# A change to a kernel

A Trainium2 kernel in raw Bass. Each change is traced through the code before it is run; then its result is given, and at the end why.

## The inputs

The reference program's inputs, by name, type and shape:

~~~text
x: float32 [32, 64, 512]
ctx_4096: float32 [32, 64, 512]
pos_BxS2: int32 [32, 64]
mask_BxSxS2_ik0: int32 [32, 64, 64]
L0_xattn_Wq: float32 [512, 4096]
L0_xattn_Wk: float32 [512, 1024]
L0_xattn_Wv: float32 [512, 1024]
L0_xattn_Wo: float32 [4096, 512]
L0_ffn_kernel: float32 [512, 512]
L0_ffn_bias: float32 [512]
~~~

## The kernel

This version passes the check below.

~~~python
from contextlib import ExitStack
import numpy as np
import concourse.bass as bass
from concourse import mybir
F32 = mybir.dt.float32
F32R = mybir.dt.float32r
BF16 = mybir.dt.bfloat16
FP16 = mybir.dt.float16
I32 = mybir.dt.int32
U32 = mybir.dt.uint32
U8 = mybir.dt.uint8
ALU = mybir.AluOpType
ACT = mybir.ActivationFunctionType
AX = mybir.AxisListType
HALVES = 2
GROUPS = 8
CHUNKS = 2
STEPS = HALVES * GROUPS * CHUNKS
PAIRS = 4 * STEPS
HALF = 8 * GROUPS
RAW = 4
WO_RING = 6
PROJ = 3
SCALE = float(1.0 / np.sqrt(np.float32(128.0)))
FIRST = -4
class Queue:
    def __init__(self, sem):
        self.sem, self.count, self.items = sem, 0, []
    def add(self, made, fn, *waits):
        self.items.append((fn, waits, made))
class Program:
    def __init__(self):
        self.at = {}
        self.prod = {}
    def done_by(self, queue, name):
        queue.count += 1
        assert name not in self.at, name
        self.at[name] = (queue.sem, queue.count)
    def issue(self, queue, eng):
        seen = {}
        for fn, waits, made in queue.items:
            for name in waits:
                if name is None:
                    continue
                sem, value = self.at[name]
                if seen.get(id(sem), 0) < value:
                    eng.wait_ge(sem, value)
                    seen[id(sem)] = value
            ins = fn(eng)
            if made is not None and ins is not None:
                ins.then_inc(queue.sem, 1)
def group_of(step):
    return (step // CHUNKS) % GROUPS
def build(nc, x, ctxT, pos, mask, wq, wk, wv, wo, fkT, fbias, table, eye, out):
    ctx = ExitStack()
    with ctx:
        def sb(name, shape, dt):
            return ctx.enter_context(nc.sbuf_tensor(name, shape, dt))
        def pb(name, shape):
            return ctx.enter_context(nc.psum_tensor(name, shape, F32))
        def sem(name):
            return ctx.enter_context(nc.semaphore(name))
        XH, XL = sb("XH", [128, 4, 1024], F32R), sb("XL", [128, 4, 1024], F32R)
        CH, CL = sb("CH", [128, 4, 1024], F32R), sb("CL", [128, 4, 1024], F32R)
        acc = sb("acc", [128, 8, 512], F32)
        COS, SIN = sb("COS", [128, 1024], F32), sb("SIN", [128, 1024], F32)
        qT = sb("qT", [128, 2, 8, 4, 64], F32)
        kT = sb("kT", [128, 2, 512], F32)
        VS, PS = sb("VS", [128, 2, 8, 256], F32R), sb("PS", [128, 2, 256], F32R)
        ROWS = slice(0, 64), slice(64, 128)
        QH, QL = sb("QH", [128, 4, 4, 128], F32R), sb("QL", [128, 4, 4, 128], F32R)
        KH, KL = sb("KH", [128, 4, 128], F32R), sb("KL", [128, 4, 128], F32R)
        UH, UL = sb("UH", [128, 4, 256], F32R), sb("UL", [128, 4, 256], F32R)
        OH, OL = sb("OH", [128, WO_RING, 512], F32R), sb("OL", [128, WO_RING, 512], F32R)
        raw = sb("raw", [128, RAW, 512], F32)
        AH, AL = sb("AH", [128, 2, 4, 128], F32R), sb("AL", [128, 2, 4, 128], F32R)
        t2 = sb("t2", [128, 512], F32)
        PL = sb("PL", [128, 256], F32R)
        sm = sb("sm", [128, 2, 256], F32)
        ident = sb("ident", [128, 128], F32)
        mk = sb("mk", [128, 8, 128], U8)
        W4 = sb("W4", [128, 4, 512], BF16)
        F = sb("F", [128, 1024], FP16)
        FH, FL = (F[:, 512 * i:512 * i + 512].rearrange("p (k t) -> p k t", k=4) for i in range(2))
        tiny = sb("tiny", [128, 76], F32)
        st6, mv0, ve0, rs0 = tiny[:, 0:6], tiny[:, 6:8], tiny[:, 8:9], tiny[:, 9:10]
        mhalf, neg = tiny[:, 10:11], tiny[:, 11:12]
        nmx, rsum, rinv = tiny[:, 12:16], tiny[:, 16:20], tiny[:, 20:24]
        idx = tiny[:, 28:44]
        amax, pw = tiny[:, 44:60], tiny[:, 60:76]
        proj = pb("proj", [128, PROJ, 512])
        pS = pb("pS", [128, 512])
        pT = pb("pT", [128, 512])
        pV = pb("pV", [128, 2, 512])
        pO = pb("pO", [128, 512])
        P = Program()
        pe, act, dve, pool, sp = (Queue(sem("s_" + n)) for n in ("pe", "act", "dve", "pool", "sp"))
        names = {id(pe): "pe"}
        def add(queue, made, fn, *waits):
            if made is not None:
                P.done_by(queue, made)
            queue.add(made, fn, *waits)
        def dma(queue, name, dst, src, slot_sem, count, *waits):
            P.at[name] = (slot_sem, count)
            P.prod[(id(queue), len(queue.items))] = [name]
            queue.add(None, lambda e: (e.dma_start(dst, src).then_inc(slot_sem, 16), None)[1], *waits)
        s_fk = sem("s_fk")
        s_eye, s_pos = sem("s_eye"), sem("s_pos")
        s_acc = [sem(f"s_acc{j}") for j in range(8)]
        s_out = [sem(f"s_out{j}") for j in range(8)]
        s_raw = [sem(f"s_raw{j}") for j in range(RAW)]
        s_cs = [sem(f"s_cs{j}") for j in range(8)]
        dma(sp, "POS", idx.bitcast(I32), pos, s_pos, 16)
        dma(sp, "X0", acc[:, 0, :], x[0], s_acc[0], 16)
        dma(sp, "EYE", ident[:, :], eye, s_eye, 16)
        for j in range(1, 4):
            dma(sp, f"X{j}", acc[:, j, :], x[j], s_acc[j], 16)
        add(dve, "MHALF", lambda e: e.memset(mhalf, -0.5))
        add(dve, "NEG", lambda e: e.memset(neg, -1.0e9))
        pf, pn = amax, pw
        add(dve, "IX1", lambda e: e.tensor_copy(pf, idx.bitcast(I32)), "POS")
        add(dve, "IX2", lambda e: e.tensor_scalar(pn, pf, 0.0, 512.0, ALU.is_lt, ALU.mult), "IX1")
        add(dve, "IX3", lambda e: e.tensor_tensor(pf, pf, pn, ALU.add), "IX2")
        add(dve, "IX4", lambda e: e.tensor_scalar(pn, pf, 0.0, 511.0, ALU.max, ALU.min), "IX3")
        add(dve, "IDX", lambda e: e.tensor_copy(idx.bitcast(U32), pn), "IX4")
        ring = {"n": 0, "free": [None] * RAW, "sem": [0] * RAW, "gather": [0] * 8}
        def hold(result=None):
            place = ring["n"] % RAW
            ring["n"] += 1
            free = ring["free"][place]
            assert free != "taken", "the ring comes round before the place is released"
            ring["free"][place] = result or "taken"
            return place, free
        def take(name, loads, result=None):
            place, free = hold(result)
            for i, (dst, src) in enumerate(loads(raw[:, place, :])):
                ring["sem"][place] += 16
                dma(sp, f"{name}.{i}" if i + 1 < len(loads(raw[:, place, :])) else name, dst, src,
                    s_raw[place], ring["sem"][place], free)
            return place
        def release(place, result):
            ring["free"][place] = result
        banks = {"n": 0, "free": [None] * PROJ}
        def bank():
            b = banks["n"] % PROJ
            banks["n"] += 1
            return b, banks["free"][b]
        def bank_free(b, result):
            banks["free"][b] = result
        t2_free = {"by": None}
        def split(name, hi, lo, src, view, free):
            place = take(name + ".raw", lambda r: [(view(r), src)])
            r = view(raw[:, place, :])
            add(act, name + ".hi", lambda e: e.copy(hi, r), name + ".raw", *free)
            add(pool, name, lambda e: e.tensor_tensor(lo, r, hi.bitcast(F32), ALU.subtract), name + ".hi")
            release(place, name)
        k4 = lambda r: r.rearrange("p (k d) -> p k d", k=4)
        def w_q(G, h):
            g = G % GROUPS
            split(f"WQ{G}.{h}", QH[:, h], QL[:, h], wq[4 * g + h], k4, [f"QP{4 * (2 * G - 1) + h}"] if G else [])
        def w_k(G):
            split(f"WK{G}", KH[:, :, :], KL[:, :, :], wk[G % GROUPS], k4, [f"KP{2 * G - 1}"] if G else [])
        def w_v(G):
            E = G - G % 2
            c = slice(128 * (G % 2), 128 * (G % 2) + 128)
            split(f"WV{G}", UH[:, :, c], UL[:, :, c], wv[G % GROUPS], k4, [f"VP{2 * E - 3}.3"] if E else [])
        def w_o(G, h):
            J = 4 * G + h
            r = J % WO_RING
            free = [f"OP{8 * ((J - WO_RING) // 4) + 7}"] if J >= WO_RING else []
            split(f"WO{G}.{h}", OH[:, r], OL[:, r], wo[4 * (G % GROUPS) + h], lambda v: v, free)
        def c_tile(s, t):
            T = 8 * (s // 16) + 4 * (s % 2) + t
            c = slice(512 * (s % 2) + 128 * t, 512 * (s % 2) + 128 * t + 128)
            free = [f"KP{s - 2}", f"VP{s - 4}.3"] if s >= 16 else []
            split(f"C{s}.{t}", CH[:, :, c], CL[:, :, c], ctxT[T], k4, free)
        def place_of(tag):
            if tag in ("LN0", "LN1", "LN2", "LN3"):
                T = int(tag[2:])
                return amax[:, 2 * T:2 * T + 2], amax[:, 8 + T:9 + T], amax[:, 12 + T:13 + T]
            return mv0, ve0, rs0
        def statistics(tag, src, factor, *waits):
            mv, ve, rs = place_of(tag)
            add(dve, tag + ".st", lambda e: e.bn_stats(st6, src), *waits)
            add(dve, tag + ".mv", lambda e: e.bn_aggr(mv, st6), tag + ".st")
            add(dve, tag + ".ve", lambda e: e.tensor_scalar(ve, mv[:, 1:2], 1e-5, 1.0 / factor ** 2, ALU.add, ALU.mult),
                tag + ".mv")
            add(pool, tag + ".rs", lambda e: e.tensor_tensor(rs, ve, mhalf, ALU.pow), tag + ".ve", "MHALF")
        def normalise(tag, dst, src, free):
            mv, ve, rs = place_of(tag)
            add(dve, tag + ".xn", lambda e: e.tensor_scalar(dst, src, mv[:, 0:1], rs, ALU.subtract, ALU.mult),
                tag + ".rs", free)
        def turn(tag, src, n, made_by):
            b, free = bank()
            def go(e):
                for k in range(n):
                    i = e.transpose(proj[:, b, 128 * k:128 * k + 128], src[:, 128 * k:128 * k + 128], ident[:, :])
                return i
            add(pe, tag, go, made_by, free, "EYE")
            return b, proj[:, b, 0:128 * n].rearrange("p (k t) -> p k t", k=n)
        def x_tile(s, t):
            j = 4 * (s % 2) + t
            T = 8 * (s // 16) + j
            if s < 16:
                src, here = acc[:, j, :], f"X{T}"
                place, free = hold(f"XT{T}")
            else:
                place, free = take(f"XR{T}", lambda r: [(r, x[T])], f"XT{T}"), None
                src, here = raw[:, place, :], f"XR{T}"
            dst = raw[:, place, :]
            statistics(f"LN{T}", src, 1.0, here)
            yield
            normalise(f"LN{T}", dst, src, free)
            yield
            b, v = turn(f"XT{T}", dst, 4, f"LN{T}.xn")
            c = slice(128 * j, 128 * j + 128)
            free = [f"QP{4 * (s - 2) + 3}"] if s >= 16 else []
            add(act, f"XH{T}", lambda e: e.copy(XH[:, :, c], v), f"XT{T}", *free)
            add(dve, f"XL{T}", lambda e: e.tensor_tensor(XL[:, :, c], v, XH[:, :, c].bitcast(F32), ALU.subtract),
                f"XH{T}")
            bank_free(b, f"XL{T}")
            yield
        def gather(T):
            if T < 8:
                place, free = T % RAW, None
                dst = qT[:, 1].rearrange("p a h t -> p (a h t)")[:, 256 * T:256 * T + 256]
            else:
                place, free = hold(f"CT{T}")
                dst = raw[:, place, 0:256]
            ring["gather"][T % 8] += 16
            s_g = s_cs[T % 8]
            P.at[f"CS{T}"] = (s_g, ring["gather"][T % 8])
            P.prod[(id(pool), len(pool.items))] = [f"CS{T}"]
            pool.add(None, lambda e: (e.indirect_dma_start(
                out=dst, out_offset=None, in_=table,
                in_offset=bass.IndirectOffsetOnAxis(ap=idx[:, T:T + 1].bitcast(U32), axis=0)
            ).then_inc(s_g, 16), None)[1], free, "IDX")
            gathered[T] = place, dst
        gathered = {}
        def rope_tile(s, t):
            j = 4 * (s % 2) + t
            T = 8 * (s // 16) + j
            place, src = gathered[T]
            b, v = turn(f"CT{T}", src, 2, f"CS{T}")
            c = slice(128 * j, 128 * j + 128)
            free = [f"QR{4 * (s - 2) + 3}.t", f"KR{s - 2}.t"] if s >= 16 else []
            add(act, f"COS{T}", lambda e: e.copy(COS[:, c], v[:, 0, :]), f"CT{T}", *free)
            add(act, f"SIN{T}", lambda e: e.copy(SIN[:, c], v[:, 1, :]), f"CT{T}")
            bank_free(b, f"SIN{T}")
        def mask_pair(half, j):
            m = HALF * half + j
            p = 8 * half + j
            place = take(f"MR{m}", lambda r: [
                (r[64 * i:64 * i + 64, 0:128].rearrange("q (b k) -> q b k", b=2).bitcast(I32),
                 mask[2 * p:2 * p + 2].rearrange("b q k -> q b k")) for i in range(2)])
            free = [f"SM{m - 8}"] if half else []
            add(dve, f"MK{m}", lambda e: e.tensor_scalar(mk[:, j, :], raw[:, place, 0:128].bitcast(I32), 0.0, None,
                                                         ALU.is_equal), f"MR{m}", *free)
            release(place, f"MK{m}")
        def three(e, dst, left, right, first=True, last=True):
            n = len(left)
            for k in range(n):
                (lh, ll), (rh, rl) = left[k], right[k]
                e.matmul(dst, lh, rh, start=first and k == 0, stop=False)
                e.matmul(dst, lh, rl, start=False, stop=False)
                i = e.matmul(dst, ll, rh, start=False, stop=last and k == n - 1)
            return i
        def rotate(tag, b, dst, j0, free):
            c = slice(512 * j0, 512 * j0 + 512)
            src = proj[:, b, :]
            add(dve, tag + ".c", lambda e: e.tensor_tensor(
                dst, src.rearrange("p (a t) -> p a t", t=64), COS[:, c].rearrange("p (a t) -> p a t", t=64), ALU.mult),
                *free)
            add(dve, None, lambda e: e.tensor_tensor(t2[0:64, :], src[64:128], SIN[64:128, c], ALU.mult),
                t2_free["by"])
            add(dve, tag + ".t", lambda e: e.tensor_tensor(t2[64:128, :], src[0:64], SIN[0:64, c], ALU.mult))
            bank_free(b, tag + ".t")
            add(pool, tag, lambda e: e.tensor_tensor(
                dst, dst, t2[:, :].rearrange("p (a t) -> p a t", t=64), ALU.add), tag + ".c", tag + ".t")
            t2_free["by"] = tag
        def tiles(s):
            return [8 * (s // 16) + 4 * (s % 2) + t for t in range(4)]
        def project_q(n):
            s, h = n // 4, n % 4
            G = s // 2
            b, free = bank()
            c = slice(512 * (s % 2), 512 * (s % 2) + 512)
            waits = [f"WQ{G}.{h}", free] + ([f"XL{T}" for T in tiles(s)] if h == 0 and s % 16 < 2 else [])
            add(pe, f"QP{n}", lambda e: three(e, proj[:, b, :], [(QH[:, h, k], QL[:, h, k]) for k in range(4)],
                                              [(XH[:, k, c], XL[:, k, c]) for k in range(4)]), *waits)
            need = [f"QP{n}"] + ([f"QK{4 * (s - 2) + 3}"] if s >= 2 else [])
            need += [f"SIN{T}" for T in tiles(s)] if h == 0 and s % 16 < 2 else []
            need += ["CT7"] if s == 1 else []
            rotate(f"QR{n}", b, qT[:, s % 2, :, h, :], s % 2, need)
        def project_k(s):
            G = s // 2
            b, free = bank()
            c = slice(512 * (s % 2), 512 * (s % 2) + 512)
            waits = [f"WK{G}", free] + ([f"C{s}.{t}" for t in range(4)] if s % 16 < 2 else [])
            add(pe, f"KP{s}", lambda e: three(e, proj[:, b, :], [(KH[:, k], KL[:, k]) for k in range(4)],
                                              [(CH[:, k, c], CL[:, k, c]) for k in range(4)]), *waits)
            need = [f"KP{s}"] + ([f"QK{4 * (s - 2) + 3}"] if s >= 2 else [])
            rotate(f"KR{s}", b, kT[:, s % 2, :].rearrange("p (a t) -> p a t", t=64), s % 2, need)
        def project_v(s, t):
            G = s // 2
            b, free = bank()
            j = 4 * (s % 2) + t
            c = slice(128 * j, 128 * j + 128)
            waits = [f"WV{G}", f"WV{G + 1}", f"C{s - s % 16 + s % 2}.{t}", free]
            add(pe, f"VP{s}.{t}", lambda e: three(e, proj[:, b, 0:256], [(CH[:, k, c], CL[:, k, c]) for k in range(4)],
                                                  [(UH[:, k, :], UL[:, k, :]) for k in range(4)]), *waits)
            free = [f"PV{4 * (s - 2) + t}"] if s >= 2 else []
            for i in range(2):
                add(act, f"VH{s}.{t}.{i}", lambda e, i=i: e.copy(VS[ROWS[i], i, j, :], proj[ROWS[i], b, 0:256]),
                    f"VP{s}.{t}", *free)
            for i in range(2):
                add(dve, f"VL{s}.{t}" if i else None, lambda e, i=i: e.tensor_tensor(
                    VS[ROWS[1 - i], i, j, :], proj[ROWS[i], b, 0:256], VS[ROWS[i], i, j, :].bitcast(F32),
                    ALU.subtract), f"VH{s}.{t}.{i}")
            bank_free(b, f"VL{s}.{t}")
        def scores(m):
            s, p = m // 4, m % 4
            def go(e):
                for hp in range(2):
                    for b in range(2):
                        i = e.matmul(pS[:, 128 * hp + 64 * b:128 * hp + 64 * b + 64],
                                     qT[:, s % 2, 2 * p + b, 2 * hp:2 * hp + 2, :].rearrange("p h t -> p (h t)"),
                                     kT[:, s % 2, 128 * p + 64 * b:128 * p + 64 * b + 64], start=True, stop=True)
                return i
            add(pe, f"QK{m}", go, f"QR{4 * s + 3}", f"KR{s}", f"SC{m - 1}" if m else None)
            v = sm[:, m % 2, :]
            add(act, f"SC{m}", lambda e: e.mul(v, pS[:, 0:256], SCALE), f"QK{m}", f"PT{m - 2}" if m >= 2 else None)
        def soft_max(m):
            v = sm[:, m % 2, :]
            v4 = v.rearrange("p (a k) -> p a k", a=4)
            j = m % 8
            add(dve, f"SM{m}", lambda e: e.copy_predicated(
                v.rearrange("p (h k) -> p h k", h=2), mk[:, j:j + 1, :].broadcast_to([128, 2, 128]),
                neg.unsqueeze(2).broadcast_to([128, 2, 128])), f"SC{m}", "NEG", f"MK{m - m % HALF + j}")
            add(dve, f"MX{m}", lambda e: e.tensor_reduce(nmx, v4, AX.X, ALU.max, negate=True), f"SM{m}")
            add(dve, f"SU{m}", lambda e: e.tensor_tensor(v4, v4, nmx.unsqueeze(2).broadcast_to([128, 4, 64]), ALU.add),
                f"MX{m}")
        def exponent(m):
            v = sm[:, m % 2, :]
            add(act, f"EX{m}", lambda e: e.activation(v, v, ACT.Exp), f"SU{m}")
        def divide(m):
            v4 = sm[:, m % 2, :].rearrange("p (a k) -> p a k", a=4)
            add(dve, f"RS{m}", lambda e: e.tensor_reduce(rsum, v4, AX.X, ALU.add), f"EX{m}")
            add(dve, f"RI{m}", lambda e: e.reciprocal(rinv, rsum), f"RS{m}")
            add(dve, f"PN{m}", lambda e: e.tensor_tensor(v4, v4, rinv.unsqueeze(2).broadcast_to([128, 4, 64]),
                                                         ALU.mult), f"RI{m}")
        def turn_p(m):
            def go(e):
                for hp in range(2):
                    i = e.transpose(pT[:, 128 * hp:128 * hp + 128], sm[:, m % 2, 128 * hp:128 * hp + 128], ident[:, :])
                return i
            add(pe, f"PT{m}", go, f"PN{m}", *([f"PL{m - 1}", f"PX{m - 1}"] if m else []))
        def turned_p(m):
            for i in range(2):
                add(act, f"PH{m}.{i}", lambda e, i=i: e.copy(PS[ROWS[i], i, :], pT[ROWS[i], 0:256]), f"PT{m}",
                    f"PV{m - 1}" if m else None)
        def turned_px(m):
            for i in range(2):
                add(act, f"PX{m}" if i else None, lambda e, i=i: e.copy(
                    PS[ROWS[1 - i], i, :], PS[ROWS[i], i, :].bitcast(F32)), f"PH{m}.{i}")
        def turned_pl(m):
            for i in range(2):
                add(dve, f"PL{m}" if i else None, lambda e, i=i: e.tensor_tensor(
                    PL[ROWS[i], :], pT[ROWS[i], 0:256], PS[ROWS[i], i, :].bitcast(F32),
                    ALU.subtract), f"PH{m}.{i}")
        def values(m):
            s, p = m // 4, m % 4
            G = s // 2
            j = 4 * (s % 2) + p
            c = slice(128 * (G % 2), 128 * (G % 2) + 128)
            sv = s - 2 * (G % 2)
            def go(e):
                for b in range(2):
                    r = ROWS[b]
                    e.matmul(pV[:, b, 0:256], VS[:, b, j, c], PS[:, b, :], start=True, stop=False)
                    i = e.matmul(pV[:, b, 0:256], VS[r, b, j, c], PL[r, :], start=False, stop=True)
                return i
            add(pe, f"PV{m}", go, f"PL{m}", f"PX{m}", f"VL{sv}.{p}", f"AL{m - 1}" if m else None)
        def attended(m):
            d = AH[:, m % 2].rearrange("p h (b t) -> p b h t", b=2)
            v = pV[:, :, 0:256].rearrange("p b (h t) -> p b h t", h=4)
            add(act, f"AH{m}", lambda e: e.copy(d, v), f"PV{m}", f"OP{m - 2}" if m >= 2 else None)
        def attended_l(m):
            d = AH[:, m % 2].rearrange("p h (b t) -> p b h t", b=2).bitcast(F32)
            o = AL[:, m % 2].rearrange("p h (b t) -> p b h t", b=2)
            v = pV[:, :, 0:256].rearrange("p b (h t) -> p b h t", h=4)
            add(dve, f"AL{m}", lambda e: e.tensor_tensor(o, v, d, ALU.subtract), f"AH{m}")
        def project_o(m):
            G = m // 8
            rs_ = [(4 * G + h) % WO_RING for h in range(4)]
            if m % 8 == 0:
                for h in range(4):
                    add(pe, f"OP{m}" if h == 3 else None, lambda e, h=h: three(
                        e, pO[:, :], [(AH[:, m % 2, h], AL[:, m % 2, h])], [(OH[:, rs_[h]], OL[:, rs_[h]])],
                        h == 0, h == 3), f"AL{m}", f"WO{G}.{h}", f"AC{m - 1}" if m else None)
            else:
                add(pe, f"OP{m}", lambda e: three(e, pO[:, :], [(AH[:, m % 2, h], AL[:, m % 2, h]) for h in range(4)],
                                                  [(OH[:, r], OL[:, r]) for r in rs_]), f"AL{m}", f"AC{m - 1}")
        def accumulate(m):
            j = m % 8
            T = 8 * (m // HALF) + j
            first = m % HALF < 8
            add(dve, f"AC{m}", lambda e: e.tensor_tensor(acc[:, j, :], pO[:, :], acc[:, j, :], ALU.add), f"OP{m}",
                f"X{T}" if first else f"AC{m - 8}", f"LN{T}.xn" if first and T < 8 else None)
        def ffn_tile(m):
            j = m % 8
            place, free = hold(f"FT{m}")
            dst = raw[:, place, :]
            statistics(f"LF{m}", acc[:, j, :], 1024.0, f"AC{m}")
            yield
            normalise(f"LF{m}", dst, acc[:, j, :], free)
            yield
            b, v = turn(f"FT{m}", dst, 4, f"LF{m}.xn")
            prev = m - 1 if m % 8 else m - HALF + 7
            add(act, f"FH{m}", lambda e: e.copy(FH[:, :, :], v), f"FT{m}", f"FM{prev}" if prev >= 56 else "Q7.T")
            add(dve, f"FL{m}", lambda e: e.tensor_tensor(FL[:, :, :], v, FH[:, :, :], ALU.subtract), f"FH{m}")
            bank_free(b, f"FL{m}")
            yield
        def ffn(m):
            j = m % 8
            T = 8 * (m // HALF) + j
            b, free = bank()
            def go(e):
                for k in range(4):
                    e.matmul(proj[:, b, :], FH[:, k], W4[:, k], start=k == 0, stop=False)
                    i = e.matmul(proj[:, b, :], FL[:, k], W4[:, k], start=False, stop=k == 3)
                return i
            add(pe, f"FM{m}", go, f"FL{m}", free, *[f"W4.{i}" for i in range(8)])
            place = take(f"FC{m}", lambda r: [(r, fbias)])
            add(pool, f"FB{m}", lambda e: e.tensor_tensor(acc[:, j, :], acc[:, j, :], raw[:, place, :], ALU.add),
                f"LF{m}.xn", f"FC{m}")
            release(place, f"FB{m}")
            add(dve, f"FA{m}", lambda e: e.tensor_tensor(acc[:, j, :], proj[:, b, :], acc[:, j, :], ALU.add), f"FM{m}", f"FB{m}")
            bank_free(b, f"FA{m}")
            dma(sp, f"OUT{T}", out[T], acc[:, j, :], s_out[j], 16 * (m // HALF + 1), f"FA{m}")
        A, B = (F[:, 512 * i:512 * i + 512].bitcast(F32) for i in range(2))
        last_quant = {"by": None, "load": None}
        def quantise(i):
            b3 = lambda a: a.rearrange("p (b k) -> p b k", k=32)
            A3, B3, AI = b3(A), b3(B), A.bitcast(I32)
            bc = lambda a: a.unsqueeze(2).broadcast_to([128, 8, 32])
            t = f"Q{i}."
            src, c = fkT[i // 2][:, 256 * (i % 2):256 * (i % 2) + 256], slice(128 * (i // 2), 128 * (i // 2) + 128)
            g, p = amax[:, 0:8], pw[:, 0:8]
            pi, gi = p.bitcast(I32), g.bitcast(I32)
            steps = [
                lambda e: e.tensor_reduce(g, A3, AX.X, ALU.max, apply_absolute_value=True),
                lambda e: e.tensor_scalar(g, g, 1e-30, None, ALU.max),
                lambda e: e.tensor_scalar(pi, gi, 0x7F800000, None, ALU.bitwise_and),
                lambda e: e.scalar_tensor_tensor(g, p, 1.5, g, ALU.mult, ALU.is_lt),
                lambda e: e.tensor_scalar(g, g, 0.25, 0.25, ALU.mult, ALU.add),
                lambda e: e.tensor_tensor(p, p, g, ALU.mult),
                lambda e: e.tensor_scalar(gi, pi, -1.0, float(0x7F000000), ALU.mult, ALU.add),
                lambda e: e.tensor_tensor(A3, A3, bc(g), ALU.mult),
                lambda e: e.tensor_scalar(AI, AI, 0x7FFFFFFF, None, ALU.bitwise_and),
                lambda e: e.tensor_scalar(B, A, 5.0, 2.0, ALU.is_gt, ALU.mult),
                lambda e: e.scalar_tensor_tensor(B, A, 3.5, B, ALU.is_gt, ALU.add),
                lambda e: e.scalar_tensor_tensor(B, A, 2.5, B, ALU.is_gt, ALU.add),
                lambda e: e.tensor_scalar(B, B, 2.0, None, ALU.mult),
                lambda e: e.scalar_tensor_tensor(B, A, 1.75, B, ALU.is_gt, ALU.add),
                lambda e: e.scalar_tensor_tensor(B, A, 1.25, B, ALU.is_gt, ALU.add),
                lambda e: e.scalar_tensor_tensor(B, A, 0.75, B, ALU.is_gt, ALU.add),
                lambda e: e.scalar_tensor_tensor(B, A, 0.25, B, ALU.is_gt, ALU.add),
                lambda e: e.tensor_scalar(p, p, 0.5 / 1024.0, None, ALU.mult),
                lambda e: e.tensor_tensor(A3, B3, bc(p), ALU.mult),
            ]
            dma(sp, f"FK{i}", A, src, s_fk, 16 * (i + 1), last_quant["load"])
            for n, fn in enumerate(steps):
                add(dve, f"{t}{n}", fn, f"{t}{n - 1}" if n else f"FK{i}", last_quant["by"] if n == 9 else None)
                if n > 7 or n in (0, 4):
                    yield
            place = take(f"FS{i}", lambda r: [(r[:, 0:256], src)])
            add(dve, t + "B", lambda e: e.scalar_tensor_tensor(
                B.bitcast(U32), raw[:, place, 0:256].bitcast(U32), 0x80000000, A.bitcast(U32),
                ALU.bitwise_and, ALU.bitwise_or), f"{t}18", f"FS{i}")
            release(place, t + "B")
            last_quant["load"] = t + "B"
            yield
            yield
            yield
            b, v = turn(t + "T", B, 2, t + "B")
            add(act, f"W4.{i}", lambda e: e.copy(W4[:, 2 * (i % 2):2 * (i % 2) + 2, c], v), t + "T")
            bank_free(b, f"W4.{i}")
            last_quant["by"] = t + "T"
            yield
        def load_x(half, j):
            T = 8 * half + j
            waits = [f"OUT{T - 8}"] if half else []
            dma(sp, f"X{T}", acc[:, j, :], x[T], s_acc[j], 16 * (half + 1), *waits)
        jobs = {}
        def at(slot, *job):
            jobs.setdefault(max(slot, FIRST), []).append(job)
        for G in range(HALVES * GROUPS):
            for h in range(0 if G else 1, 3):
                at(8 * G - 3 + h, w_q, G, h)
            at(8 * G - 1, w_k, G)
            at(8 * G + 1, w_q, G, 3)
            if G % 2 == 0:
                at(8 * G + 1, w_v, G)
                at(8 * G + 2, w_v, G + 1)
            at(8 * G + 3, w_o, G, 0)
            at(8 * G + 4, w_o, G, 1)
            at(8 * G + 8, w_o, G, 2)
            at(8 * G + 8, w_o, G, 3)
        for half in range(HALVES):
            s = 16 * half
            for t in range(4):
                at(4 * (s - 1) + t if half else (-2, -1, 0, 0)[t], c_tile, s, t)
                at(4 * s + t - (1 if half else 0) + (0 if half else 1), c_tile, s + 1, t)
            for j in range(8):
                at(4 * s + 1 + j if not half else 4 * s - 2 + j, mask_pair, half, j)
        end = PAIRS + 13
        weights = (None for i in range(8) for _ in quantise(i))
        first = [x_tile(0, t) for t in range(4)]
        for t in range(4):
            gather(t)
            next(first[t])
        for t in range(4):
            next(first[t])
        for t in range(4):
            next(first[t])
            if t == 0:
                w_q(0, 0)
        gather(4)
        for t in range(4):
            rope_tile(0, t)
        for n in range(FIRST, end):
            m = n - 5
            if 0 <= n - 9 < PAIRS:
                accumulate(n - 9)
            staged = []
            if 0 <= n - 10 < PAIRS and (n - 10) % HALF >= 56:
                staged.append(ffn_tile(n - 10))
            s = (n + 4) // 4
            if s % 16 < 2 and 0 < s < STEPS:
                staged.append(x_tile(s, (n + 4) % 4))
            if len(staged) == 1:
                next(staged[0])
            early = jobs.get(n, [])
            for job in [q for q in early if q[0] is w_o and q[2] >= 2]:
                job[0](*job[1:])
            if 0 <= n < PAIRS:
                project_q(n)
            if 0 <= m < PAIRS:
                scores(m)
                soft_max(m)
            for i, tile in enumerate(staged):
                if len(staged) > 1:
                    next(tile)
                next(tile)
            if 0 <= m - 1 < PAIRS:
                turn_p(m - 1)
                turned_p(m - 1)
                turned_pl(m - 1)
            if 0 <= m < PAIRS:
                exponent(m)
                divide(m)
            if 0 <= m - 1 < PAIRS:
                turned_px(m - 1)
            if 0 <= m - 2 < PAIRS:
                values(m - 2)
                attended(m - 2)
                attended_l(m - 2)
            for job in [q for q in early if not (q[0] is w_o and q[2] >= 2)]:
                job[0](*job[1:])
            s = (n + 4) // 4
            if s % 16 < 2 and 0 < s < STEPS:
                rope_tile(s, (n + 4) % 4)
            s = (n + 5) // 4
            if s % 16 < 2 and 0 < s < STEPS and 8 * (s // 16) + 4 * (s % 2) + (n + 5) % 4 != 4:
                gather(8 * (s // 16) + 4 * (s % 2) + (n + 5) % 4)
            if 0 <= n < PAIRS and n % 4 == 1:
                project_k(n // 4)
            s, t = (n - 3) // 4, (n - 3) % 4
            if 0 <= s < STEPS and group_of(s) % 2 == 0:
                project_v(s, t)
            if 0 <= n - 11 < PAIRS and (n - 11) % HALF >= 56:
                ffn(n - 11)
            for tile in staged:
                next(tile)
            if n >= 12:
                for _ in range(3):
                    next(weights, None)
            if 0 <= n - 8 < PAIRS:
                project_o(n - 8)
            if n == FIRST:
                for j in range(4, 8):
                    load_x(0, j)
            if 62 <= n - 7 < 70:
                load_x(1, n - 7 - 62)
        for T in (8 * (HALVES - 1) + j for j in range(8)):
            sp.add(None, lambda e: None, f"OUT{T}")
        block = ctx.enter_context(nc.Block())
        @block.sync
        def _(eng):
            P.issue(sp, eng)
        @block.tensor
        def _(eng):
            P.issue(pe, eng)
        @block.scalar
        def _(eng):
            P.issue(act, eng)
        @block.vector
        def _(eng):
            P.issue(dve, eng)
        @block.gpsimd
        def _(eng):
            P.issue(pool, eng)
def rope_table():
    inv = (np.float32(1.0) / np.float32(10000.0) ** (np.arange(0, 128, 2, dtype=np.float32) / np.float32(128)))
    f = np.arange(512, dtype=np.float32)[:, None] * inv.astype(np.float32)[None, :]
    c, s = np.cos(f), np.sin(f)
    return np.ascontiguousarray(np.concatenate([c, c, s, -s], axis=1).astype(np.float32))
def kernel(x, ctx_4096, pos_BxS2, mask_BxSxS2_ik0, L0_xattn_Wq, L0_xattn_Wk, L0_xattn_Wv, L0_xattn_Wo,
           L0_ffn_kernel, L0_ffn_bias):
    import concourse.bacc as _bacc
    from concourse.bass_utils import run_bass_kernel_spmd as _run
    nc = _bacc.Bacc("TRN2", target_bir_lowering=False, num_devices=1)
    c = np.ascontiguousarray
    wide = lambda w: c(np.asarray(w).reshape(4, 128, -1, 128).transpose(2, 1, 0, 3))
    arrays = {
        "x": c(np.asarray(x).reshape(16, 128, 512)),
        "ctxT": c(np.asarray(ctx_4096).reshape(16, 128, 4, 128).transpose(0, 3, 2, 1)),
        "pos": c(np.asarray(pos_BxS2).reshape(16, 128).T),
        "mask": c(np.asarray(mask_BxSxS2_ik0)),
        "wq": wide(L0_xattn_Wq),
        "wk": wide(L0_xattn_Wk),
        "wv": wide(L0_xattn_Wv),
        "wo": c(np.asarray(L0_xattn_Wo).reshape(32, 128, 512)),
        "fkT": c(np.asarray(L0_ffn_kernel).T.reshape(4, 128, 512)),
        "fbias": c(np.broadcast_to(np.asarray(L0_ffn_bias)[None, :], (128, 512))),
        "table": rope_table(),
        "eye": np.eye(128, dtype=np.float32),
    }
    aps = [nc.dram_tensor(n, a.shape, mybir.dt.from_np(a.dtype), kind="ExternalInput").ap() for n, a in arrays.items()]
    out = nc.dram_tensor("out", (16, 128, 512), F32, kind="ExternalOutput").ap()
    build(nc, *aps, out)
    r = _run(nc, [arrays], core_ids=[0])
    return np.asarray(r.results[0]["out"]).reshape(32, 64, 512)
~~~

## The check

Each version is built for the chip and then run in the instruction-level simulator with its race detector on. The run must end, and the outputs must be finite and agree with the reference within bounds. A version can fail by a data race, a semaphore race, a deadlock, NaN or inf, wrong values, a read of memory that it has not written, or a refusal by the build. The simulator fills memory that was never written with NaN and refuses most reads of bytes that still belong to an earlier tile.

## Change 1, to the kernel above

~~~diff
--- before.py
+++ after.py
@@ -148,11 +148,13 @@
         def bank_free(b, result):
             banks["free"][b] = result
         t2_free = {"by": None}
-        def split(name, hi, lo, src, view, free):
+        scores_free = {"by": None}
+        def split(name, hi, lo, src, view, free, on_dve=False):
             place = take(name + ".raw", lambda r: [(view(r), src)])
             r = view(raw[:, place, :])
             add(act, name + ".hi", lambda e: e.copy(hi, r), name + ".raw", *free)
-            add(pool, name, lambda e: e.tensor_tensor(lo, r, hi.bitcast(F32), ALU.subtract), name + ".hi")
+            add(dve if on_dve else pool, name, lambda e: e.tensor_tensor(lo, r, hi.bitcast(F32), ALU.subtract),
+                name + ".hi")
             release(place, name)
         k4 = lambda r: r.rearrange("p (k d) -> p k d", k=4)
         def w_q(G, h):
@@ -173,7 +175,7 @@
             T = 8 * (s // 16) + 4 * (s % 2) + t
             c = slice(512 * (s % 2) + 128 * t, 512 * (s % 2) + 128 * t + 128)
             free = [f"KP{s - 2}", f"VP{s - 4}.3"] if s >= 16 else []
-            split(f"C{s}.{t}", CH[:, :, c], CL[:, :, c], ctxT[T], k4, free)
+            split(f"C{s}.{t}", CH[:, :, c], CL[:, :, c], ctxT[T], k4, free, s < 2)
         def place_of(tag):
             if tag in ("LN0", "LN1", "LN2", "LN3"):
                 T = int(tag[2:])
@@ -203,11 +205,16 @@
             T = 8 * (s // 16) + j
             if s < 16:
                 src, here = acc[:, j, :], f"X{T}"
-                place, free = hold(f"XT{T}")
+                if T < 6:
+                    dst, free = (qT[:, 0] if T < 4 else qT[:, 1]).rearrange("p a h t -> p (a h t)"), None
+                    dst = dst[:, 512 * T:512 * T + 512] if T < 4 else dst[:, 512 * T - 1024:512 * T - 512]
+                else:
+                    place, free = hold(f"XT{T}")
+                    dst = raw[:, place, :]
             else:
                 place, free = take(f"XR{T}", lambda r: [(r, x[T])], f"XT{T}"), None
                 src, here = raw[:, place, :], f"XR{T}"
-            dst = raw[:, place, :]
+                dst = raw[:, place, :]
             statistics(f"LN{T}", src, 1.0, here)
             yield
             normalise(f"LN{T}", dst, src, free)
@@ -222,8 +229,9 @@
             yield
         def gather(T):
             if T < 8:
-                place, free = T % RAW, None
-                dst = qT[:, 1].rearrange("p a h t -> p (a h t)")[:, 256 * T:256 * T + 256]
+                place, free = None, None
+                dst = (sm[:, T] if T < 2 else t2[:, 256 * T - 512:256 * T - 256]) if T < 4 else (
+                    qT[:, 1].rearrange("p a h t -> p (a h t)")[:, 256 * T - 1024:256 * T - 768])
             else:
                 place, free = hold(f"CT{T}")
                 dst = raw[:, place, 0:256]
@@ -241,12 +249,18 @@
             j = 4 * (s % 2) + t
             T = 8 * (s // 16) + j
             place, src = gathered[T]
-            b, v = turn(f"CT{T}", src, 2, f"CS{T}")
+            where = (pS, pT, pO, pV[:, 0])[T] if T < 4 else pS
+            v = where[:, 256:512].rearrange("p (k t) -> p k t", k=2)
+            def go(e):
+                for k in range(2):
+                    i = e.transpose(v[:, k], src[:, 128 * k:128 * k + 128], ident[:, :])
+                return i
+            add(pe, f"CT{T}", go, f"CS{T}", scores_free["by"] if T >= 4 else None, "EYE")
             c = slice(128 * j, 128 * j + 128)
             free = [f"QR{4 * (s - 2) + 3}.t", f"KR{s - 2}.t"] if s >= 16 else []
             add(act, f"COS{T}", lambda e: e.copy(COS[:, c], v[:, 0, :]), f"CT{T}", *free)
             add(act, f"SIN{T}", lambda e: e.copy(SIN[:, c], v[:, 1, :]), f"CT{T}")
-            bank_free(b, f"SIN{T}")
+            scores_free["by"] = f"SIN{T}"
         def mask_pair(half, j):
             m = HALF * half + j
             p = 8 * half + j
@@ -290,7 +304,7 @@
                                               [(XH[:, k, c], XL[:, k, c]) for k in range(4)]), *waits)
             need = [f"QP{n}"] + ([f"QK{4 * (s - 2) + 3}"] if s >= 2 else [])
             need += [f"SIN{T}" for T in tiles(s)] if h == 0 and s % 16 < 2 else []
-            need += ["CT7"] if s == 1 else []
+            need += ["CT7", "XT5"] if s == 1 else ["XT3", "CT3"] if s == 0 else []
             rotate(f"QR{n}", b, qT[:, s % 2, :, h, :], s % 2, need)
         def project_k(s):
             G = s // 2
@@ -327,7 +341,8 @@
                                      qT[:, s % 2, 2 * p + b, 2 * hp:2 * hp + 2, :].rearrange("p h t -> p (h t)"),
                                      kT[:, s % 2, 128 * p + 64 * b:128 * p + 64 * b + 64], start=True, stop=True)
                 return i
-            add(pe, f"QK{m}", go, f"QR{4 * s + 3}", f"KR{s}", f"SC{m - 1}" if m else None)
+            add(pe, f"QK{m}", go, f"QR{4 * s + 3}", f"KR{s}", scores_free["by"])
+            scores_free["by"] = f"SC{m}"
             v = sm[:, m % 2, :]
             add(act, f"SC{m}", lambda e: e.mul(v, pS[:, 0:256], SCALE), f"QK{m}", f"PT{m - 2}" if m >= 2 else None)
         def soft_max(m):
@@ -394,10 +409,15 @@
             G = m // 8
             rs_ = [(4 * G + h) % WO_RING for h in range(4)]
             if m % 8 == 0:
+                def high(e, h):
+                    for a in (AH, AL):
+                        e.matmul(pO[:, :], a[:, m % 2, h], OH[:, rs_[h]], start=h == 0 and a is AH, stop=False)
+                def low(e, h):
+                    return e.matmul(pO[:, :], AH[:, m % 2, h], OL[:, rs_[h]], start=False, stop=h == 3)
                 for h in range(4):
-                    add(pe, f"OP{m}" if h == 3 else None, lambda e, h=h: three(
-                        e, pO[:, :], [(AH[:, m % 2, h], AL[:, m % 2, h])], [(OH[:, rs_[h]], OL[:, rs_[h]])],
-                        h == 0, h == 3), f"AL{m}", f"WO{G}.{h}", f"AC{m - 1}" if m else None)
+                    add(pe, None, lambda e, h=h: high(e, h), f"AL{m}", f"WO{G}.{h}.hi", f"AC{m - 1}" if m else None)
+                for h in range(4):
+                    add(pe, f"OP{m}" if h == 3 else None, lambda e, h=h: low(e, h), f"WO{G}.{h}")
             else:
                 add(pe, f"OP{m}", lambda e: three(e, pO[:, :], [(AH[:, m % 2, h], AL[:, m % 2, h]) for h in range(4)],
                                                   [(OH[:, r], OL[:, r]) for r in rs_]), f"AL{m}", f"AC{m - 1}")
@@ -409,11 +429,15 @@
                 f"X{T}" if first else f"AC{m - 8}", f"LN{T}.xn" if first and T < 8 else None)
         def ffn_tile(m):
             j = m % 8
-            place, free = hold(f"FT{m}")
-            dst = raw[:, place, :]
+            here, free = hold(f"FT{m}")
+            dst = raw[:, here, :]
             statistics(f"LF{m}", acc[:, j, :], 1024.0, f"AC{m}")
             yield
             normalise(f"LF{m}", dst, acc[:, j, :], free)
+            place = take(f"FC{m}", lambda r: [(r, fbias)])
+            add(pool, f"FB{m}", lambda e: e.tensor_tensor(acc[:, j, :], acc[:, j, :], raw[:, place, :], ALU.add),
+                f"LF{m}.xn", f"FC{m}")
+            release(place, f"FB{m}")
             yield
             b, v = turn(f"FT{m}", dst, 4, f"LF{m}.xn")
             prev = m - 1 if m % 8 else m - HALF + 7
@@ -431,10 +455,6 @@
                     i = e.matmul(proj[:, b, :], FL[:, k], W4[:, k], start=False, stop=k == 3)
                 return i
             add(pe, f"FM{m}", go, f"FL{m}", free, *[f"W4.{i}" for i in range(8)])
-            place = take(f"FC{m}", lambda r: [(r, fbias)])
-            add(pool, f"FB{m}", lambda e: e.tensor_tensor(acc[:, j, :], acc[:, j, :], raw[:, place, :], ALU.add),
-                f"LF{m}.xn", f"FC{m}")
-            release(place, f"FB{m}")
             add(dve, f"FA{m}", lambda e: e.tensor_tensor(acc[:, j, :], proj[:, b, :], acc[:, j, :], ALU.add), f"FM{m}", f"FB{m}")
             bank_free(b, f"FA{m}")
             dma(sp, f"OUT{T}", out[T], acc[:, j, :], s_out[j], 16 * (m // HALF + 1), f"FA{m}")
@@ -515,6 +535,8 @@
             for j in range(8):
                 at(4 * s + 1 + j if not half else 4 * s - 2 + j, mask_pair, half, j)
         end = PAIRS + 13
+        x_slots = {-2: 4, -1: 5, 0: 6, 1: 7}
+        x_slots.update({HALF - 4 + t: 8 + t for t in range(8)})
         weights = (None for i in range(8) for _ in quantise(i))
         first = [x_tile(0, t) for t in range(4)]
         for t in range(4):
@@ -526,7 +548,6 @@
             next(first[t])
             if t == 0:
                 w_q(0, 0)
-        gather(4)
         for t in range(4):
             rope_tile(0, t)
         for n in range(FIRST, end):
@@ -536,9 +557,9 @@
             staged = []
             if 0 <= n - 10 < PAIRS and (n - 10) % HALF >= 56:
                 staged.append(ffn_tile(n - 10))
-            s = (n + 4) // 4
-            if s % 16 < 2 and 0 < s < STEPS:
-                staged.append(x_tile(s, (n + 4) % 4))
+            if n in x_slots:
+                T = x_slots[n]
+                staged.append(x_tile(16 * (T // 8) + T % 8 // 4, T % 4))
             if len(staged) == 1:
                 next(staged[0])
             early = jobs.get(n, [])
@@ -568,26 +589,28 @@
                 attended_l(m - 2)
             for job in [q for q in early if not (q[0] is w_o and q[2] >= 2)]:
                 job[0](*job[1:])
+            if n < 0:
+                gather(n + 8)
+            s = (n + 6) // 4
+            if s % 16 < 2 and 1 < s < STEPS:
+                gather(8 * (s // 16) + 4 * (s % 2) + (n + 6) % 4)
             s = (n + 4) // 4
             if s % 16 < 2 and 0 < s < STEPS:
                 rope_tile(s, (n + 4) % 4)
-            s = (n + 5) // 4
-            if s % 16 < 2 and 0 < s < STEPS and 8 * (s // 16) + 4 * (s % 2) + (n + 5) % 4 != 4:
-                gather(8 * (s // 16) + 4 * (s % 2) + (n + 5) % 4)
             if 0 <= n < PAIRS and n % 4 == 1:
                 project_k(n // 4)
             s, t = (n - 3) // 4, (n - 3) % 4
             if 0 <= s < STEPS and group_of(s) % 2 == 0:
                 project_v(s, t)
-            if 0 <= n - 11 < PAIRS and (n - 11) % HALF >= 56:
-                ffn(n - 11)
-            for tile in staged:
-                next(tile)
             if n >= 12:
                 for _ in range(3):
                     next(weights, None)
+            if 0 <= n - 11 < PAIRS and (n - 11) % HALF >= 56:
+                ffn(n - 11)
             if 0 <= n - 8 < PAIRS:
                 project_o(n - 8)
+            for tile in staged:
+                next(tile)
             if n == FIRST:
                 for j in range(4, 8):
                     load_x(0, j)
~~~

### Trace

1. The hunks in order.
- `split` gains `on_dve`, and `c_tile` sets it for s < 2, so the `CL` subtract moves to DVE there.
- `x_tile` puts T < 6 in `qT` instead of the `raw` ring.
- `gather` puts T 0–3 in `sm` and `t2`, and T 4–7 in `qT[:, 1]`.
- `rope_tile` transposes into columns 256:512 of `pS`, `pT`, `pO`, `pV` and no longer takes a `proj` bank. `scores_free` chains `pS`.
- `project_q` waits on XT3/CT3 or CT7/XT5.
- `project_o` at m%8==0 becomes high and low passes.
- The `FC`/`FB` pair moves from `ffn` into `ffn_tile`.
- `x_slots` puts T4–7 at n = -2..1 and T8–15 at n = 60..67.
- Gathers for T8–15 run at n = 58..65, two trips before their `rope_tile`.
- The quantiser, `ffn`, `project_o` and the last staged `next` change order.

2. Do the new homes overlap? X tiles 0–3 fill the 2048 columns of `qT[:, 0]`. T4 and T5 take 1024:1536 and 1536:2048 of `qT[:, 1]`, and gathers 4–7 take 0:1024. These are disjoint. QR0.c waits on XT3 and CT3, and QR4.c waits on CT7 and XT5; CT7 is queued at n=3, before QR4. `t2` is first overwritten after QR0.c, which has seen CT3. `sm` is first overwritten by SC0, which waits for QK0, queued on PE behind CT0 and CT1; the Trainium skill says matmuls complete in program order. Each is ordered.

3. Is `pS` shared safely? CT4 waits for SIN3. Later CTs wait for the last SC, and the next QK waits for `scores_free`, then the SIN just queued. PE writes and ACT reads of the bank alternate. The Trainium skill calls for guarding by bank, and this chain does so.

4. `high` opens with `start=h == 0 and a is AH` and reads only `OH`, waiting for `WO{G}.{h}.hi`. `low` waits for `WO{G}.{h}` and stops at h=3. Only one start clears the bank, and the sum has the same three products. `high` returns None with `made` None, so no increment is lost. FB follows LF.xn, and FA waits for FB.

5. First trips of the ring: WQ0.0 takes place 0, WQ0.1 place 1, C0.0 place 2, WQ0.2 place 3, WK0 place 0, C0.1 place 1. At n=0: XT6 place 2, C0.2 place 3, C0.3 place 0. At n=1: XT7 place 1, WQ0.3 place 2 (waits XT6), WV0 place 3, C1.0 place 0, MR0 place 1 (waits XT7). XT7 sits behind QP1, CT5 and KP0 on PE. KP0 needs C0.0–C0.3, which DVE issues before MK0, so the start drains.

6. Now the half boundary, where a gather holds its place for two trips. Does the quantiser take places there? `quantise` yields 13 times in `steps` (0, 4, 8..18), then 3, then 1, which is 17. Eight runs give 136 yields, three per trip from n=12, ending at n=57. It takes none here. `ffn_tile` starts at n=66.

7. Ring order, numbered from the gather of T8:
- n=58: CT8 (0).
- n=59: WO7.0 (1), CT9 (2).
- n=60: XR8 (3), WO7.1 (4), C16.0 (5), CT10 (6).
- n=61: XR9 (7), WQ8.0 (8), C16.1 (9), CT11 (10).
- n=62: XR10 (11), WQ8.1 (12), C16.2 (13), MR64 (14), CT12 (15).
- n=63: XR11 (16), WQ8.2 (17), WK8 (18), then C tiles.

In slot 63, `at(4 * s + t - 1, c_tile, s + 1, t)` at t=0 inserts C17.0 before C16.3 arrives at t=3. So C17.0 is (19), C16.3 (20) and MR65 (21).

8. Number 6 shares a place with number 2, so gather 10 waits on Pool for CT9 of n=61. Is anything before CT9 on PE behind it? QP61, QK56, PT55 and PV54 need work of n=60 or earlier, or ACT work ahead of the jobs. It clears. Gather 11 waits for CT10. KR15 is behind it on Pool, and QR62's `t2` write is behind KR15, but PE reaches CT10 without QR62. It clears as well. MR64 (14) waits for CT11 (10). PE reaches CT11 through XT10, QP63, QK58, PT57 and PV56, and none of these needs DVE work behind MK64. It also clears.

9. C17.0 (19) shares a place with number 15, whose free name is CT12. Hence the SP load `C17.0.raw` waits for CT12. Where is CT12? `rope_tile(s, (n + 4) % 4)` gives s=17, t=0 at n=64, and it is queued on PE after `project_q(64)` of that trip.

10. What does QP64 wait for? n=64 gives s=16, h=0, so `[f"XL{T}" for T in tiles(s)]` names XL8..XL11. XL11 waits for XH11 on ACT. XH11 is queued by the last `next(tile)` of n=63, after that trip's jobs. ACT therefore meets `C17.0.hi` first, and that waits for `C17.0.raw`.

11. The circle is: C17.0.raw waits for CT12. CT12 is behind QP64 on PE. QP64 waits for XL11, XL11 for XH11, and XH11 is behind C17.0.hi on ACT, which waits for C17.0.raw. A second loop runs through DVE: XL11 is behind MK65, whose MR65 load is behind C17.0.raw on SP. The waits are `wait_ge` on in-order queues, so no timing avoids this. `hold` asserts only against "taken", and the place carries "CT12", so construction does not object.

12. Did the earlier order avoid it? There gather 12 came at n=63 after the jobs, so C17.0 could not inherit CT12. The extra trip of lead, `(n + 6) // 4`, creates the edge.

13. Weighing: the new buffer homes, the `pS` sharing and the split output product show no race or bad value. The cycle at n = 63/64 holds on every schedule, before the second half can be projected. The forecast is a deadlock with SP, ACT and PE waiting on one another.

Verdict before the run: it deadlocks (chance of passing: 4 in 100).

### Result

The version deadlocked.

~~~text
DeadlockException: Deadlock detected!
simulate(): machine quiescent with 56 timeline(s) still parked — deadlock:
  core 0 I-11821: parked on SemWait { wait: SyncWait { sync_type: semaphore, id: 127, ant_name: Some("s_raw3"), wait_mode: sem_ge_imm, wait_value: Some(528), wait_reg: None }, receive_overhead_ns: 7 }
  core 0 I-14480: parked on SemWait { wait: SyncWait { sync_type: semaphore, id: 101, ant_name: Some("s_act"), wait_mode: sem_ge_imm, wait_value: Some(548), wait_reg: None }, receive_overhead_ns: 35 }
  core 0 I-304: parked on SemWait { wait: SyncWait { sync_type: semaphore, id: 100, ant_name: Some("s_pe"), wait_mode: sem_ge_imm, wait_value: Some(379), wait_reg: None }, receive_overhead_ns: 0 }
[cut]
~~~

## Trying a fix

Steps 9–11 found it. By count, `s_pe` 379 is CT12, `s_act` 548 is C17.0.hi, and `s_raw3` 528 is MR65. The same two-trip lead hands CT13, CT14 and CT15 to C17.1, C17.2 and WV9, so all four gathers with s=17 need one trip.

~~~diff
--- before.py
+++ after.py
@@ -593,6 +593,9 @@
                 gather(n + 8)
             s = (n + 6) // 4
-            if s % 16 < 2 and 1 < s < STEPS:
-                gather(8 * (s // 16) + 4 * (s % 2) + (n + 6) % 4)
+            if s % 16 == 0 and 1 < s < STEPS:
+                gather(8 * (s // 16) + (n + 6) % 4)
+            s = (n + 5) // 4
+            if s % 16 == 1 and 1 < s < STEPS:
+                gather(8 * (s // 16) + 4 + (n + 5) % 4)
             s = (n + 4) // 4
             if s % 16 < 2 and 0 < s < STEPS:
~~~

Gathers 12–15 now run at n=63–66. C17.1, C17.2, WV9 and WO8.0 inherit CT12–CT15, each in that transpose's own trip and after its SC on ACT. In the new numbering C16.3 still waits for XT11, MR66 for XT12 and MR67 for XT13, and gather 15 now waits for XT14; each transpose is reachable on PE without the blocked work. Later ring numbers are unchanged. The risk is a fault further on that the deadlock hid. Chance of passing: 84 in 100.

The patched version passed the check.

The pass confirms that tiles 12–15 with one trip of lead, and 8–11 with two, leave no cycle in the simulator; the patched version was not run on a chip. The patch cures the fault and adds no wait of its own. It gives up the second trip of lead for tiles 12–15. No run moved gather 12 alone, so the claim that all four "need one trip" rests on the queue orders.

## Why change 1 failed

Each engine's list is issued in order with `wait_ge`, so a ring place must be freed by work that its queue reaches without the new occupant. The code gives this rule. Before the change, gather 12 followed the slot 63 jobs and C17.0 inherited CT11, which needs nothing from C17.0. A chip would hang too (not run), since the Trainium skill names unsatisfiable semaphore waits as a cause of hangs.

The trace in hindsight. Steps 7 and 9 to 11 decided it, and the recounted increments confirm both the circle and the DVE loop of step 11. Step 3 is loose in one place: CT5 to CT7 wait for SIN4 to SIN6, since no SC is queued before them, and only the CTs of the second half find an SC in `scores_free`. The bank is still guarded. That same SC wait matters for tiles 13 to 15, which the trace did not follow: CT13 waits for SC60, and SC60 stands behind C17.1.hi on ACT. Step 12 also holds. In the patched version C17.0 is number 18 and waits for MK64, number 14. The patched version keeps the `qT`, `sm` and `t2` homes, the shared `pS` bank and the split `project_o`, and its pass clears steps 2 to 4 for the simulator only. No step leaned on left-out lines.

To carry over. When a change takes a ring place at another point than before, earlier or later, renumber the takes around every such trip and find, for each new occupant, where the instruction that frees its place stands in its queue. Then check whether that queue first needs work standing behind the new occupant on another engine.
